# A change to a kernel

A Trainium2 kernel in raw Bass for eight cores. Each change is traced through the code before it is run; then its result is given, and at the end why.

## The inputs

The reference program's inputs, by name, type and shape, before any split over the cores:

~~~text
L0_attn_x: float32 [4, 4096, 1024]
L0_attn_wq: float32 [1024, 1024]
L0_attn_wk: float32 [256, 1024]
L0_attn_wv: float32 [256, 1024]
L0_attn_wo: float32 [1024, 1024]
L0_attn_q_norm_w: float32 [64]
L0_attn_k_norm_w: float32 [64]
L0_ffn_W_r: float32 [1024, 1024]
L0_ffn_W_k: float32 [1024, 1024]
L0_ffn_W_v: float32 [1024, 1024]
L0_ffn_mu_r: float32 [1024]
L0_ffn_mu_k: float32 [1024]
~~~

## The kernel

This version passes the check below. Parts that the changes do not touch are left out, as marked.

~~~python
import numpy as np
import concourse.bass as bass
import concourse.mybir as mybir
from concourse.bass_utils import run_bass_kernel_spmd
F32 = mybir.dt.float32
AF = mybir.ActivationFunctionType
ALU = mybir.AluOpType
D = 1024
NCH = 8
NH = 16
HD = 64
B, L = 4, 4096
CORE_T = 2048
HALO = 16
TILE = 512
NT = CORE_T // TILE
TT = TILE + HALO
BLOCKS = [(0, 112), (112, 112), (224, 112), (336, 112), (448, 64)]
NSTEP = 2 * len(BLOCKS)
NU = 11
NLOAD = 22
NEG = -1e30
SHIFT = 8.0
def _consts():
    c = {}
    sl = np.array([2.0 ** (-0.5 * (h + 1)) for h in range(NH)], dtype=np.float64)
    m = np.full((128, 2, 2, 4, 112), NEG, dtype=np.float64)
    for i in range(112):
        for j in range(i, i + 17):
            for pair in range(2):
                for par in range(2):
                    for r in range(4):
                        m[j, pair, par, r, i] = sl[2 * pair + par + 4 * r] * (j - i - 16) - SHIFT
    c["mask"] = m.astype(np.float32).reshape(128, 1792)
    p = np.arange(128)
    c["blk"] = ((p[:, None] // 64) == (p[None, :] // 64)).astype(np.float32) / 64.0
    selq = np.zeros((128, 64), dtype=np.float32)
    selqt = np.zeros((128, 256), dtype=np.float32)
    for par in range(2):
        for half in range(2):
            selq[64 * half:64 * half + 64, 32 * par + 2 * par + half] = 1.0 / 64.0
            for j in range(4):
                selqt[32 * j + 2 * par + half, 128 * par + 64 * half:128 * par + 64 * half + 64] = 1.0
    c["selq"], c["selqt"] = selq, selqt
    return c
QA11, QA12, QA22, QS3, QS1, QS2, QS4 = range(7)
KQ, QM, QL, F0, F1, R0, R1, O0, O1, W0, W1 = range(NU)
XN, XK, XR, AT, KA = range(5)
PROD = [XN, XN, XN, XK, XK, XR, XR, AT, AT, KA, KA]
LOADS = [[0, 1], [2, 3], [4], [6, 7], [8, 9], [10, 11], [12, 13], [14, 15], [16, 17], [18, 19], [20, 21]]
VLOAD = 5
def build_program():
    nc = bass.Bass("TRN2", target_bir_lowering=False, dynamic_dma_scratch_size=1024)
    xin = nc.dram_tensor("xin", [D, CORE_T + HALO], F32, kind="ExternalInput").ap()
    yout = nc.dram_tensor("yout", [D, CORE_T], F32, kind="ExternalOutput").ap()
    w_all = nc.dram_tensor("w_all", [NLOAD * 128, 2048], F32, kind="ExternalInput").ap()
    c_mask = nc.dram_tensor("c_mask", [128, 1792], F32, kind="ExternalInput").ap()
    c_blk = nc.dram_tensor("c_blk", [128, 128], F32, kind="ExternalInput").ap()
    c_selq = nc.dram_tensor("c_selq", [128, 64], F32, kind="ExternalInput").ap()
    c_selqt = nc.dram_tensor("c_selqt", [128, 256], F32, kind="ExternalInput").ap()
    c_vec = nc.dram_tensor("c_vec", [128, 32], F32, kind="ExternalInput").ap()
    sb = lambda name, shape: nc.alloc_sbuf_tensor(name, shape, F32).ap()
    pm = lambda name, shape: nc.alloc_psum_tensor(name, shape, F32).ap()
# ... lines 64 to 72 left out
    u2buf = sb("u2buf", [128, 512])
    u3buf = sb("u3buf", [128, 512])
    kbuf = sb("kbuf", [128, 2 * TT])
    vbuf = sb("vbuf", [128, 5 * 256])
    pbuf = sb("pbuf", [128, 2 * 1024])
    rden = sb("rden", [128, 448])
    ksq = sb("ksq", [128, 2 * TILE])
    khs = sb("khs", [128, 2 * HALO])
    bhd = sb("bhd", [128, 4 * HALO])
    qstd = sb("qstd", [128, TILE])
    sumx = sb("sumx", [128, TT])
    sumsq = sb("sumsq", [128, TT])
    lna = sb("lna", [128, TT])
    lnb = sb("lnb", [128, TT])
    mask = sb("mask", [128, 1792])
    blk = sb("blk", [128, 128])
    selq = sb("selq", [128, 64])
    selqt = sb("selqt", [128, 256])
    vec = sb("vec", [128, 32])
    onesd = sb("onesd", [128, 128])
    ones64 = sb("ones64", [128, 64])
    psS = pm("psS", [128, 1024])
    psN = pm("psN", [128, 512])
    psO = pm("psO", [128, 512])
    psD = [pm("psD0", [128, 512]), pm("psD1", [128, 512]), pm("psD2", [128, 512]), pm("psD3", [128, 512])]
    SCALE, EPS_LN, EPS_RMS, ZERO, FIRST = (vec[:, i:i + 1] for i in range(5))
    QNW, KNW = vec[:, 5:6], vec[:, 6:7]
    MUR = [vec[:, 8 + i:9 + i] for i in range(NCH)]
    MUK = [vec[:, 16 + i:17 + i] for i in range(NCH)]
    v3 = lambda ap, n: ap.rearrange("p (c t) -> p c t", t=n)
    ch = lambda buf, ci: buf[:, TILE * ci: TILE * ci + TILE]
    xnc = lambda ci, lo, n: xn[:, TT * ci + lo: TT * ci + lo + n]
    xn3, xry3, xkr3, kact3, qbuf3 = v3(xn, TT), v3(xry, TILE), v3(xkr, TILE), v3(kact, TILE), v3(qbuf, TILE)
    kbuf3, ct3, mask4 = v3(kbuf, TT), v3(pbuf, TILE), v3(mask, 448)
    RAW = {XN: xn3[:, :, HALO:TT], XK: xkr3, XR: xry3, AT: qbuf3, KA: kact3}
    def tparts(tt, prod):
        t4 = tbufs[(5 * tt + prod) % 2].rearrange("p (k c t) -> p k c t", k=4, c=4)
        t3 = t4[:, 2] if prod == XN else RAW[prod][:, 0:4, 256:512]
        return t4[:, 0], t4[:, 1], t3, t4[:, 3]
    sqparts = [kact, tbufs[1]]
    def quarter(j, row, col):
        tok = slice(256 * col, 256 * col + 256)
        if j == KQ:
            ktok = slice(HALO + 256 * col, HALO + 256 * col + 256)
            return [(0, 256, kbuf3[:, row:row + 1, ktok]), (256, 512, qbuf3[:, 4 * row:4 * row + 1, tok])]
        if j == QM:
            return [(0, 512, qbuf3[:, 4 * row + 1:4 * row + 3, tok])]
        if j == QL:
            return [(0, 256, qbuf3[:, 4 * row + 3:4 * row + 4, tok])]
        if j in (F0, F1):
            return [(0, 512, kact3[:, 4 * row + 2 * (j - F0):4 * row + 2 * (j - F0) + 2, tok])]
        if j in (R0, R1):
            return [(0, 512, xkr3[:, 4 * row + 2 * (j - R0):4 * row + 2 * (j - R0) + 2, tok])]
        return [(0, 512, ct3[:, 2 * row:2 * row + 2, tok])]
    width = lambda j: 256 * len(LOADS[j])
    sem = lambda name: nc.semaphore(name).__enter__()
    s_const, s_vec, s_init, s_x = sem("const"), sem("vec"), sem("init"), sem("x")
    s_x0 = [[sem("x0h%dc%d" % (h, i)) for i in range(NCH)] for h in range(2)]
    s_wa, s_sumx = sem("wa"), sem("sumx")
    s_w = [sem("w0"), sem("w1"), sem("w2"), sem("w3")]
    s_s12, s_s34 = sem("s12"), sem("s34")
    s_free = [sem("free%d" % i) for i in range(4)]
    s_p1, s_p6, s_p2, s_p7, s_p4, s_p3 = (sem(n) for n in ("p1", "p6", "p2", "p7", "p4", "p3"))
    s_p1c, s_u2, s_u3, s_c22, s_c11 = (sem(n) for n in ("p1c", "u2", "u3", "c22", "c11"))
    s_t = sem("tparts")
    s_xsq, s_sums, s_stat = sem("xsq"), sem("sums"), sem("stat")
    s_msq, s_var, s_std, s_xn = sem("msq"), sem("var"), sem("std"), sem("xn")
    s_lnsq, s_lnadd = sem("lnsq"), sem("lnadd")
    s_ksq, s_kss, s_kstd, s_kn = sem("ksq"), sem("kss"), sem("kstd"), sem("kn")
    s_bhd, s_kh, s_khsq, s_khss, s_khstd = sem("bhd"), sem("kh"), sem("khsq"), sem("khss"), sem("khstd")
    s_qsq, s_qss, s_qstd, s_qrec = sem("qsq"), sem("qss"), sem("qstd"), sem("qrec")
    s_bc, s_bco, s_qn = sem("bc"), sem("bco"), sem("qn")
    s_vmm, s_v, s_halo, s_xk, s_xr = sem("vmm"), sem("v"), sem("halo"), sem("xk"), sem("xr")
    s_s, s_mask, s_exp, s_pv, s_att = sem("s"), sem("mask"), sem("exp"), sem("pv"), sem("att")
    s_kact, s_r = sem("kact"), sem("r")
    s_xres, s_post, s_y = sem("xres"), sem("post"), sem("y")
    PARTS = [(0, HALO + 256), (HALO + 256, 256)]
    PART_PS = [(psS[:, 0:HALO + 256], psS[:, 512:768 + HALO]), (psN[:, 0:256], psO[:, 0:256])]
    order = []
    for tt in range(NT):
        for j in range(NU):
            order += [("G1", tt, j), ("G2", tt, j), ("G3", tt, j)]
            if j == QL:
                order += [("V", tt, g) for g in range(5)] + [("BC", tt, c) for c in (0, 2, 4, 6)]
    BANK = {job: (i % 4, i // 4) for i, job in enumerate(order)}
    def sync_program(e):
        def load_w(tt, pos):
            n = NLOAD * tt + pos
            dst = wslots[n % 4][:, 0:2048]
            e.dma_start(out=dst, in_=w_all[128 * pos:128 * pos + 128, :]).then_inc(s_w[n % 4], 16)
        xin3 = xin.rearrange("(c p) t -> p c t", p=128)
        yout3 = yout.rearrange("(c p) t -> p c t", p=128)
        for h, (lo, n) in enumerate(PARTS):
            for ci in range(NCH):
# ... lines 167 to 179 left out
        for tt in range(NT):
# ... lines 181 to 232 left out
    def tensor_program(e):
        def bank(job):
            b, n = BANK[job]
            if n > 0:
                e.wait_ge(s_free[b], n)
            return psD[b]
        def product(tt, j, group, quad, rhs, first):
            ps = psD[BANK[group, tt, j][0]]
            for i, pos in enumerate(LOADS[j]):
                slot = wslots[(NLOAD * tt + pos) % 4]
                for c in range(4):
                    mm = e.matmul(ps[:, 256 * i:256 * i + 256],
                                  slot[:, 512 * quad + 128 * c:512 * quad + 128 * c + 128], rhs[:, c, :],
                                  start=(first and i == 0 and c == 0), stop=(c == 3), skip_group_check=True)
            return mm
        def front(tt, j):
            prod = PROD[j]
            bank(("G1", tt, j))
            if tt == 0 and j == KQ:
                e.wait_ge(s_wa, 32)
            else:
                for pos in LOADS[j]:
                    n = NLOAD * tt + pos
                    e.wait_ge(s_w[n % 4], 16 * (n // 4 + 1))
            if j == KQ:
                e.wait_ge(s_xn, 2 * tt + 1)
            elif j == F0:
                e.wait_ge(s_xk, tt + 1)
            elif j == R0:
                e.wait_ge(s_xr, tt + 1)
            elif j == O0:
                e.wait_ge(s_att, NSTEP * tt + NSTEP)
            elif j == W0:
                e.wait_ge(s_kact, 4 * tt + 4)
            product(tt, j, "G1", QA11, RAW[prod][:, 0:4, 0:256], True).then_inc(s_p1, 1)
        def weighed(tt, j):
            return (NLOAD - 1) * tt + LOADS[j][-1] + (1 if j <= QL else 0)
        def p6(tt, j):
            t = 4 * (5 * tt + PROD[j])
            bank(("G2", tt, j))
            e.wait_ge(s_s12, weighed(tt, j))
            e.wait_ge(s_t, t + 2)
            product(tt, j, "G2", QS2, tparts(tt, PROD[j])[1], True).then_inc(s_p6, 1)
        def p5(tt, j):
            bank(("G3", tt, j))
            product(tt, j, "G3", QS1, tparts(tt, PROD[j])[0], True)
        def p2(tt, j):
            if j == KQ:
                e.wait_ge(s_xn, 2 * tt + 2)
            e.wait_ge(s_p1c, NU * tt + j + 1)
            product(tt, j, "G1", QA12, RAW[PROD[j]][:, 4:8, 0:256], False).then_inc(s_p2, 1)
        def p7(tt, j):
            e.wait_ge(s_u2, NU * tt + j + 1)
            e.wait_ge(s_t, 4 * (5 * tt + PROD[j]) + 3)
            e.wait_ge(s_s34, weighed(tt, j))
            product(tt, j, "G2", QS3, tparts(tt, PROD[j])[2], False).then_inc(s_p7, 1)
        def p4(tt, j):
            e.wait_ge(s_u3, NU * tt + j + 1)
            e.wait_ge(s_t, 4 * (5 * tt + PROD[j]) + 4)
            product(tt, j, "G2", QA22, tparts(tt, PROD[j])[3], False).then_inc(s_p4, 1)
        def p3(tt, j):
            e.wait_ge(s_c22, NU * tt + j + 1)
            product(tt, j, "G3", QS4, RAW[PROD[j]][:, 4:8, 256:512], False).then_inc(s_p3, 1)
        def values_mm(tt, g):
            qoff, qlen = BLOCKS[g]
            ps = bank(("V", tt, g))
            n = NLOAD * tt + VLOAD
            wv = wslots[n % 4]
            if g == 0:
                e.wait_ge(s_w[n % 4], 16 * (n // 4 + 1))
            for ci in range(NCH):
                mm = e.matmul(ps[0:qlen + HALO, 0:256], xnc(ci, qoff, qlen + HALO),
                              wv[:, 256 * ci:256 * ci + 256], start=(ci == 0), stop=(ci == NCH - 1))
            mm.then_inc(s_vmm, 1)
        def scores(tt, st):
            qoff, qlen = BLOCKS[st // 2]
            kw, pair = qlen + HALO, st % 2
            if st == 0:
                e.wait_ge(s_qn, 8 * tt + 8)
                e.wait_ge(s_kn, tt + 1)
            if tt + st > 0:
                e.wait_ge(s_mask, NSTEP * tt + st)
            for par in range(2):
                q4 = qbuf3[64 * par:64 * par + 64, pair:8:2, qoff:qoff + qlen]
                mm = e.matmul(psS[0:kw, 512 * par:512 * par + 4 * qlen],
                              kbuf[64 * par:64 * par + 64, TT * pair + qoff:TT * pair + qoff + kw],
                              q4, start=True, stop=True)
            mm.then_inc(s_s, 1)
        def weigh(tt, st):
            qoff, qlen = BLOCKS[st // 2]
            kw, pair = qlen + HALO, st % 2
            e.wait_ge(s_exp, NSTEP * tt + st + 1)
            if st == 0:
                e.wait_ge(s_v, tt + 1)
            if tt + st > 0:
                e.wait_ge(s_att, NSTEP * tt + st)
            for par in range(2):
                p4 = pbuf[0:kw, 1024 * (st % 2) + 448 * par:1024 * (st % 2) + 448 * par + 4 * qlen]
                e.matmul(psN[64 * par:64 * par + 64, 0:4 * qlen],
                         vbuf[0:kw, 256 * (st // 2) + 128 * pair + 64 * par:256 * (st // 2) + 128 * pair + 64 * par + 64],
                         p4, start=True, stop=True)
            for par in range(2):
                p4 = pbuf[0:kw, 1024 * (st % 2) + 448 * par:1024 * (st % 2) + 448 * par + 4 * qlen]
                mm = e.matmul(psO[64 * par:64 * par + 64, 0:4 * qlen], ones64[0:kw, :],
                              p4, start=True, stop=True)
            mm.then_inc(s_pv, 1)
        def attend(tt, st):
            if st + 1 < NSTEP:
                scores(tt, st + 1)
            weigh(tt, st)
        e.wait_ge(s_init, 1)
        for h, (lo, n) in enumerate(PARTS):
            for ci in range(NCH):
                e.wait_ge(s_xsq, NCH * h + ci + 1)
                e.matmul(PART_PS[h][1], onesd[:, :], sqparts[h][:, n * ci:n * ci + n],
                         start=(ci == 0), stop=(ci == NCH - 1))
            e.wait_ge(s_sumx, h + 1)
            e.matmul(PART_PS[h][0], onesd[:, :], sumx[:, lo:lo + n], start=True, stop=True).then_inc(s_stat, 1)
        front(0, KQ)
        for tt in range(NT):
            if tt == 0:
                p2(tt, KQ)
                slot = wslots[0]
                e.wait_ge(s_bhd, 1)
                for i, (quad, rhs) in enumerate(((QA11, xn3[:, 0:4, 0:HALO]), (QA12, xn3[:, 4:8, 0:HALO]))):
                    for c in range(4):
                        e.matmul(psN[:, 0:HALO], slot[:, 512 * quad + 128 * c:512 * quad + 128 * c + 128],
                                 rhs[:, c, :], start=(i == 0 and c == 0), stop=(i == 1 and c == 3))
                e.wait_ge(s_s12, 1)
                for i, (quad, rhs) in enumerate(((QS1, xn3[:, 0:4, 0:HALO]), (QA22, v3(bhd, HALO)))):
                    for c in range(4):
                        mm = e.matmul(psO[:, 0:HALO], slot[:, 512 * quad + 128 * c:512 * quad + 128 * c + 128],
                                      rhs[:, c, :], start=(i == 0 and c == 0), stop=(i == 1 and c == 3))
                mm.then_inc(s_kh, 1)
            p6(tt, KQ)
            p5(tt, KQ)
# ... lines 369 to 371 left out
            front(tt, QM)
            p4(tt, KQ)
            p3(tt, KQ)
            if tt == 0:
# ... lines 376 to 378 left out
            for ko in range(2):
                e.wait_ge(s_ksq, tt + 1)
                e.matmul(psS[:, 512 * ko:512 * ko + 512], blk[:, :], ch(ksq, ko),
                         start=True, stop=True).then_inc(s_kss, 1)
            if tt == 0:
                e.wait_ge(s_khsq, 1)
                e.matmul(psN[:, 0:2 * HALO], blk[:, :], khs[:, :], start=True, stop=True).then_inc(s_khss, 1)
            p2(tt, QM)
            p7(tt, QM)
            front(tt, QL)
            p4(tt, QM)
            p3(tt, QM)
            p6(tt, QL)
# ... lines 392 to 394 left out
            values_mm(tt, 0)
            p4(tt, QL)
            p3(tt, QL)
            values_mm(tt, 1)
            e.wait_ge(s_qsq, 3 * tt + 3)
            if tt == 0:
                e.wait_ge(s_khstd, 1)
            for par in range(2):
                for i in range(4):
                    mm = e.matmul(psN[32 * i:32 * i + 32, :], selq[:, 32 * par:32 * par + 32],
                                  ch(kact, 2 * i + par), start=(par == 0), stop=(par == 1))
            mm.then_inc(s_qss, 1)
            for g in range(2, 5):
                values_mm(tt, g)
            e.wait_ge(s_qrec, tt + 1)
            for i in range(4):
                ps = bank(("BC", tt, 2 * i))
                e.matmul(ps[:, :], selqt[32 * i:32 * i + 32, 0:128], qstd[32 * i:32 * i + 32, :],
                         start=True, stop=True).then_inc(s_bc, 1)
            e.wait_ge(s_kstd, tt + 1)
            for i in range(4):
                ps = [psS[:, 0:512], psS[:, 512:1024], psN[:, :], psO[:, :]][i]
                e.matmul(ps, selqt[32 * i:32 * i + 32, 128:256], qstd[32 * i:32 * i + 32, :],
                         start=True, stop=True).then_inc(s_bco, 1)
            front(tt, F0)
            p6(tt, F0)
# ... lines 421 to 426 left out
            attend(tt, 1)
            p4(tt, F0)
            p3(tt, F0)
            attend(tt, 2)
# ... lines 431 to 436 left out
            front(tt, R0)
            p4(tt, F1)
            attend(tt, 5)
            p3(tt, F1)
# ... lines 441 to 447 left out
            attend(tt, 8)
            p4(tt, R0)
            p3(tt, R0)
            attend(tt, 9)
# ... lines 452 to 455 left out
            front(tt, O0)
            p4(tt, R1)
            p3(tt, R1)
            p6(tt, O0)
# ... lines 460 to 463 left out
            if tt + 1 < NT:
                e.wait_ge(s_sums, tt + 1)
                e.matmul(psN[:, :], onesd[:, :], sumx[:, HALO:TT], start=True, stop=True)
                e.matmul(psO[:, :], onesd[:, :], sumsq[:, HALO:TT], start=True, stop=True).then_inc(s_stat, 1)
            p4(tt, O0)
            p3(tt, O0)
            for j in (O1, W0, W1):
# ... lines 471 to 476 left out
                elif tt + 1 < NT:
                    front(tt + 1, KQ)
                p4(tt, j)
                p3(tt, j)
    def vector_program(e):
        def bcast(row, n):
            return row.unsqueeze(1).broadcast_to([128, n, row.shape[1]])
        def u2(tt, j):
            w, n = width(j), NU * tt + j
            e.drain()
            e.wait_ge(s_p6, n + 1)
            e.wait_ge(s_p1c, n + 1)
            e.tensor_tensor(u2buf[:, 0:w], psD[BANK["G2", tt, j][0]][:, 0:w], p1bufs[n % 2][:, 0:w],
                            op=ALU.add).then_inc(s_u2, 1)
        def u3(tt, j):
            w, n = width(j), NU * tt + j
            e.drain()
            e.wait_ge(s_p7, n + 1)
            e.tensor_tensor(u3buf[:, 0:w], psD[BANK["G2", tt, j][0]][:, 0:w], p1bufs[n % 2][:, 0:w],
                            op=ALU.add).then_inc(s_u3, 1)
            e.drain()
            for lo, hi, dst in quarter(j, 1, 1):
                op = e.tensor_tensor(dst, v3(psD[BANK["G3", tt, j][0]][:, lo:hi], 256), v3(u3buf[:, lo:hi], 256),
                                     op=ALU.add)
            op.then_inc(s_c22, 1)
        def c21(tt, j):
            n, b = NU * tt + j, BANK["G2", tt, j][0]
            e.wait_ge(s_p4, n + 1)
            for lo, hi, dst in quarter(j, 1, 0):
                op = e.tensor_tensor(dst, v3(psD[b][:, lo:hi], 256), v3(p1bufs[n % 2][:, lo:hi], 256), op=ALU.add)
            op.then_inc(s_free[b], 1)
        def c12(tt, j):
            n, b = NU * tt + j, BANK["G3", tt, j][0]
            e.wait_ge(s_p3, n + 1)
            for lo, hi, dst in quarter(j, 0, 1):
                op = e.tensor_tensor(dst, v3(psD[b][:, lo:hi], 256), v3(u2buf[:, lo:hi], 256), op=ALU.add)
            op.then_inc(s_free[b], 1)
        def t12(tt, prod):
            raw, (t1, t2, _, _) = RAW[prod], tparts(tt, prod)
            e.tensor_tensor(t1, raw[:, 0:4, 256:512], raw[:, 0:4, 0:256], op=ALU.subtract).then_inc(s_t, 1)
            e.drain()
            e.tensor_tensor(t2, raw[:, 4:8, 256:512], t1, op=ALU.subtract).then_inc(s_t, 1)
        def t3(tt, prod):
            raw = RAW[prod]
            e.tensor_tensor(tparts(tt, prod)[2], raw[:, 4:8, 256:512], raw[:, 0:4, 256:512],
                            op=ALU.subtract).then_inc(s_t, 1)
        def t4(tt, prod):
            _, t2, _, t4_ = tparts(tt, prod)
            e.drain()
            e.tensor_tensor(t4_, RAW[prod][:, 4:8, 0:256], t2, op=ALU.subtract).then_inc(s_t, 1)
        def shift_diff(c):
            e.tensor_tensor(xry3[:, c:c + 2, :], xn3[:, c:c + 2, HALO:TT], xn3[:, c:c + 2, HALO - 1:TT - 1],
                            op=ALU.subtract)
        def mix(dst, mu, ci):
            return e.scalar_tensor_tensor(ch(dst, ci), ch(xry, ci), mu[ci], xnc(ci, HALO - 1, TILE),
                                          op0=ALU.mult, op1=ALU.add)
        def k_reciprocal(i):
            e.reciprocal(ksq[:, 256 * i:256 * i + 256], ksq[:, 256 * i:256 * i + 256])
        def v_copy(tt, g):
            b, n = BANK["V", tt, g]
            kw = BLOCKS[g][1] + HALO
            e.wait_ge(s_vmm, 5 * tt + g + 1)
            e.tensor_copy(vbuf[0:kw, 256 * g:256 * g + 256], psD[b][0:kw, 0:256]).then_inc(s_free[b], 1)
        def add_mask(tt, st):
            qlen = BLOCKS[st // 2][1]
            kw, pair = qlen + HALO, st % 2
            e.wait_ge(s_s, NSTEP * tt + st + 1)
            if NSTEP * tt + st >= 2:
                e.wait_ge(s_pv, NSTEP * tt + st - 1)
            if st < 2 and tt > 0:
                e.wait_ge(s_post, 10 * tt)
            for par in range(2):
                sc = v3(psS[0:kw, 512 * par:512 * par + 4 * qlen], qlen)
                mk = v3(mask[0:kw, 896 * pair + 448 * par:896 * pair + 448 * par + 448], 112)[:, :, 0:qlen]
                pb = v3(pbuf[0:kw, 1024 * (st % 2) + 448 * par:1024 * (st % 2) + 448 * par + 4 * qlen], qlen)
                op = e.scalar_tensor_tensor(pb, sc, SCALE[0:kw, :], mk, op0=ALU.mult, op1=ALU.add)
            op.then_inc(s_mask, 1)
        def normalise(tt, st):
            qoff, qlen = BLOCKS[st // 2]
            e.wait_ge(s_pv, NSTEP * tt + st + 1)
            e.reciprocal(rden[:, 0:4 * qlen], psO[:, 0:4 * qlen])
            e.drain()
            e.tensor_tensor(qbuf3[:, st % 2:8:2, qoff:qoff + qlen], v3(psN[:, 0:4 * qlen], qlen),
                            v3(rden[:, 0:4 * qlen], qlen), op=ALU.mult).then_inc(s_att, 1)
        def post_o(tt, j):
            if j == O0:
                e.wait_ge(s_xres, 16 * (tt + 1))
            e.drain()
            for row in range(2):
                y = xry3[:, 4 * row + 2 * (j - O0):4 * row + 2 * (j - O0) + 2, :]
                e.tensor_tensor(y, y, ct3[:, 2 * row:2 * row + 2, :], op=ALU.add).then_inc(s_post, 1)
        def post_w(tt, j, row, lo, hi):
            e.wait_ge(s_r, 4 * tt + 4)
            e.wait_ge(s_c11, 4 * tt + 2 + j - W0 + 1)
            e.drain()
            st = slice(4 * row + 2 * (j - W0), 4 * row + 2 * (j - W0) + 2)
            c = ct3[:, 2 * row:2 * row + 2, lo:hi]
            e.tensor_tensor(c, c, xkr3[:, st, lo:hi], op=ALU.mult)
            e.drain()
            e.tensor_tensor(xry3[:, st, lo:hi], xry3[:, st, lo:hi], c, op=ALU.add).then_inc(s_post, 1)
        def sums_x(i):
            x3, s3 = xn3[:, :, HALO:TT], v3(ksq, TILE)
            if i == 0:
                e.tensor_tensor(s3, x3[:, 0:2, :], x3[:, 2:4, :], op=ALU.add)
            elif i < 3:
                e.drain()
                e.tensor_tensor(s3, s3, x3[:, 2 + 2 * i:4 + 2 * i, :], op=ALU.add)
            else:
                e.drain()
                e.tensor_tensor(sumx[:, HALO:TT], ch(ksq, 0), ch(ksq, 1), op=ALU.add)
        def ln_variance(n, ps, lo, hi):
            e.wait_ge(s_msq, n)
            e.scalar_tensor_tensor(lnb[:, lo:hi], ps, EPS_LN, lna[:, lo:hi],
                                   op0=ALU.add, op1=ALU.subtract).then_inc(s_var, 1)
        def ln_centre(c0, c1, ps, lo, hi):
            x = xn3[:, c0:c1, lo:hi]
            e.tensor_tensor(x, x, bcast(ps, c1 - c0), op=ALU.subtract)
        def ln_reciprocal(n, lo, hi):
            e.wait_ge(s_std, n)
            e.reciprocal(lnb[:, lo:hi], lna[:, lo:hi])
        def ln_scale(c0, c1, lo, hi):
            x = xn3[:, c0:c1, lo:hi]
            return e.tensor_tensor(x, x, bcast(lnb[:, lo:hi], c1 - c0), op=ALU.mult)
        e.memset(onesd[:, :], 1.0 / float(D))
        e.memset(ones64[:, :], 1.0).then_inc(s_init, 1)
        e.wait_ge(s_vec, 16)
        (l0, n0), (l1, n1) = PARTS
        ln_variance(1, PART_PS[0][1], 0, n0)
        ln_centre(0, 4, PART_PS[0][0], 0, n0)
        ln_centre(4, 8, PART_PS[0][0], 0, n0)
        ln_reciprocal(1, 0, n0)
        ln_variance(2, PART_PS[1][1], l1, TT)
        e.drain()
        ln_scale(0, 4, 0, n0).then_inc(s_xn, 1)
        ln_scale(4, 8, 0, n0).then_inc(s_xn, 1)
        ln_centre(0, 8, PART_PS[1][0], l1, TT)
        e.drain()
        e.tensor_tensor(v3(bhd, HALO), xn3[:, 4:8, 0:HALO], xn3[:, 0:4, 0:HALO], op=ALU.subtract).then_inc(s_bhd, 1)
        ln_reciprocal(2, l1, TT)
        e.drain()
        ln_scale(0, 8, l1, TT)
        e.drain()
        t12(0, XN)
        t3(0, XN)
        t4(0, XN)
        for tt in range(NT):
# ... lines 623 to 656 left out
            if tt == 0:
# ... lines 658 to 660 left out
                e.scalar_tensor_tensor(kbuf3[:, :, 0:HALO], kbuf3[:, :, 0:HALO], KNW,
                                       v3(khs, HALO), op0=ALU.mult, op1=ALU.mult)
            e.drain()
            e.scalar_tensor_tensor(kbuf3[:, :, HALO:TT], kbuf3[:, :, HALO:TT], KNW,
                                   v3(ksq, TILE), op0=ALU.mult, op1=ALU.mult).then_inc(s_kn, 1)
            v_copy(tt, 2)
            e.wait_ge(s_qstd, tt + 1)
# ... lines 668 to 670 left out
            v_copy(tt, 4)
            e.drain().then_inc(s_v, 1)
            for i in range(4):
                b = BANK["BC", tt, 2 * i][0]
                e.wait_ge(s_bc, 4 * tt + i + 1)
                e.scalar_tensor_tensor(ch(qbuf, 2 * i), ch(qbuf, 2 * i), QNW, psD[b][:, :],
                                       op0=ALU.mult, op1=ALU.mult).then_inc(s_free[b], 1)
            e.drain().then_inc(s_qn, 4)
            for i in range(4):
                ps = [psS[:, 0:512], psS[:, 512:1024], psN[:, :], psO[:, :]][i]
                e.wait_ge(s_bco, 4 * tt + i + 1)
                e.scalar_tensor_tensor(ch(qbuf, 2 * i + 1), ch(qbuf, 2 * i + 1), QNW, ps,
                                       op0=ALU.mult, op1=ALU.mult).then_inc(s_qn, 1)
            t3(tt, XK)
            t4(tt, XK)
            u2(tt, F0)
            add_mask(tt, 0)
            mix(xry, MUR, 0)
            mix(xry, MUR, 1)
            add_mask(tt, 1)
            normalise(tt, 0)
            u3(tt, F0)
            add_mask(tt, 2)
            normalise(tt, 1)
            c21(tt, F0)
            mix(xry, MUR, 2)
            mix(xry, MUR, 3)
            c12(tt, F0)
            add_mask(tt, 3)
            normalise(tt, 2)
            u2(tt, F1)
            mix(xry, MUR, 4)
            mix(xry, MUR, 5)
            add_mask(tt, 4)
            normalise(tt, 3)
            mix(xry, MUR, 6)
            mix(xry, MUR, 7).then_inc(s_xr, 1)
            e.drain()
            e.tensor_copy(xn3[:, :, 0:HALO], xn3[:, :, TILE:TT]).then_inc(s_halo, 1)
            u3(tt, F1)
            add_mask(tt, 5)
            normalise(tt, 4)
            t12(tt, XR)
            c21(tt, F1)
            add_mask(tt, 6)
            normalise(tt, 5)
            t3(tt, XR)
            t4(tt, XR)
            c12(tt, F1)
            u2(tt, R0)
            add_mask(tt, 7)
            normalise(tt, 6)
            add_mask(tt, 8)
            normalise(tt, 7)
            u3(tt, R0)
            add_mask(tt, 9)
            normalise(tt, 8)
            c21(tt, R0)
            c12(tt, R0)
            normalise(tt, 9)
            u2(tt, R1)
            e.drain()
            t12(tt, AT)
            t3(tt, AT)
            u3(tt, R1)
            if tt + 1 < NT:
                e.wait_ge(s_x, 16 * (tt + 1))
                for i in range(4):
                    sums_x(i)
            else:
                t4(tt, AT)
            c21(tt, R1)
            if tt + 1 < NT:
                e.wait_ge(s_lnsq, 2 * tt + 1)
                e.drain()
                e.tensor_tensor(ksq[:, :], pbuf[:, 0:1024], pbuf[:, 1024:2048], op=ALU.add).then_inc(s_lnadd, 1)
            c12(tt, R1)
            if tt + 1 < NT:
                e.wait_ge(s_lnsq, 2 * tt + 2)
                e.tensor_tensor(pbuf[:, 0:1024], pbuf[:, 0:1024], pbuf[:, 1024:2048], op=ALU.add)
                e.drain()
                e.tensor_tensor(ksq[:, :], ksq[:, :], pbuf[:, 0:1024], op=ALU.add)
            u2(tt, O0)
            if tt + 1 < NT:
# ... lines 755 to 761 left out
            if tt + 1 < NT:
                ln_variance(tt + 3, psO[:, :], HALO, TT)
            t4(tt, KA)
            c12(tt, O0)
# ... lines 766 to 768 left out
            if tt + 1 < NT:
                ln_centre(0, 4, psN[:, :], HALO, TT)
                ln_reciprocal(tt + 3, HALO, TT)
            u3(tt, O1)
            if tt + 1 < NT:
                ln_centre(4, 8, psN[:, :], HALO, TT)
            c21(tt, O1)
            c12(tt, O1)
# ... lines 777 to 797 left out
    def scalar_program(e):
        def p1_copy(tt, j):
            w, n = width(j), NU * tt + j
            e.wait_ge(s_p1, n + 1)
            e.copy(p1bufs[n % 2][:, 0:w], psD[BANK["G1", tt, j][0]][:, 0:w]).then_inc(s_p1c, 1)
        def c11(tt, j):
            n, b = NU * tt + j, BANK["G1", tt, j][0]
            e.wait_ge(s_p2, n + 1)
            if j == O0 and tt + 1 < NT:
                e.wait_ge(s_sums, tt + 1)
            if j > O0:
                e.wait_ge(s_post, 10 * tt + (2, 4, 7)[j - O1])
            for lo, hi, dst in quarter(j, 0, 0):
                op = e.copy(dst, v3(psD[b][:, lo:hi], 256))
            op.then_inc(s_free[b], 1)
            if j >= O0:
                e.drain().then_inc(s_c11, 1)
        def finished(tt, j):
            b, n = BANK["G3", tt, j]
            e.wait_ge(s_free[b], n + 1)
            e.drain()
        def exps(tt, st):
            qlen = BLOCKS[st // 2][1]
            kw = qlen + HALO
            e.wait_ge(s_mask, NSTEP * tt + st + 1)
            pb = v3(pbuf[0:kw, 1024 * (st % 2):1024 * (st % 2) + 896], 448)[:, :, 0:4 * qlen]
            bias = FIRST if tt == 0 and st < 2 else ZERO
            e.activation(pb, pb, AF.Exp, bias=bias[0:kw, :]).then_inc(s_exp, 1)
        def square_relu(tt, j):
            finished(tt, j)
            for row in range(2):
                k = kact3[:, 4 * row + 2 * (j - F0):4 * row + 2 * (j - F0) + 2, :]
                e.activation(k, k, AF.Relu)
                e.drain()
                e.activation(k, k, AF.Square).then_inc(s_kact, 1)
        def sigmoid(tt, j):
            finished(tt, j)
            for row in range(2):
                r = xkr3[:, 4 * row + 2 * (j - R0):4 * row + 2 * (j - R0) + 2, :]
                e.activation(r, r, AF.Sigmoid).then_inc(s_r, 1)
        def ln_square(n, ps, lo, hi):
            e.wait_ge(s_stat, n)
            e.activation(lna[:, lo:hi], ps, AF.Square).then_inc(s_msq, 1)
        def ln_std(n, lo, hi):
            e.wait_ge(s_var, n)
            e.activation(lna[:, lo:hi], lnb[:, lo:hi], AF.Sqrt).then_inc(s_std, 1)
        for h, (lo, n) in enumerate(PARTS):
            for ci in range(NCH):
                e.wait_ge(s_x0[h][ci], 16)
# ... lines 847 to 855 left out
        for tt in range(NT):
            c11(tt, KQ)
            p1_copy(tt, QM)
            finished(tt, KQ)
            e.activation(v3(ksq, TILE), kbuf3[:, :, HALO:TT], AF.Square).then_inc(s_ksq, 1)
            if tt == 0:
                e.wait_ge(s_kh, 1)
                for ko in range(2):
                    ps = (psN, psO)[ko]
                    e.copy(kbuf[:, TT * ko:TT * ko + HALO], ps[:, 0:HALO])
                    op = e.activation(khs[:, HALO * ko:HALO * ko + HALO], ps[:, 0:HALO], AF.Square)
                op.then_inc(s_khsq, 1)
            e.activation(kact3[:, 0:8:4, :], qbuf3[:, 0:8:4, :], AF.Square).then_inc(s_qsq, 1)
            c11(tt, QM)
            e.wait_ge(s_kss, 2 * tt + 2)
            e.activation(ksq[:, :], psS[:, :], AF.Sqrt, bias=EPS_RMS).then_inc(s_kstd, 1)
            if tt == 0:
                e.wait_ge(s_khss, 1)
                e.activation(khs[:, :], psN[:, 0:2 * HALO], AF.Sqrt, bias=EPS_RMS).then_inc(s_khstd, 1)
            p1_copy(tt, QL)
            finished(tt, QM)
            for row in range(2):
                st = slice(4 * row + 1, 4 * row + 3)
                op = e.activation(kact3[:, st, :], qbuf3[:, st, :], AF.Square)
            op.then_inc(s_qsq, 1)
            c11(tt, QL)
            finished(tt, QL)
            e.activation(kact3[:, 3:8:4, :], qbuf3[:, 3:8:4, :], AF.Square).then_inc(s_qsq, 1)
            e.wait_ge(s_qss, tt + 1)
            e.activation(qstd[:, :], psN[:, :], AF.Sqrt, bias=EPS_RMS).then_inc(s_qstd, 1)
            p1_copy(tt, F0)
            exps(tt, 0)
            c11(tt, F0)
            exps(tt, 1)
            p1_copy(tt, F1)
            exps(tt, 2)
            exps(tt, 3)
            square_relu(tt, F0)
            exps(tt, 4)
            c11(tt, F1)
            exps(tt, 5)
            p1_copy(tt, R0)
            exps(tt, 6)
            square_relu(tt, F1)
            exps(tt, 7)
            c11(tt, R0)
            exps(tt, 8)
            p1_copy(tt, R1)
            exps(tt, 9)
            sigmoid(tt, R0)
            if tt + 1 < NT:
                e.wait_ge(s_s, NSTEP * tt + NSTEP)
                e.copy(kbuf3[:, :, 0:HALO], kbuf3[:, :, TILE:TT])
                e.wait_ge(s_x, 16 * (tt + 1))
                e.wait_ge(s_pv, NSTEP * tt + NSTEP)
                e.activation(v3(pbuf, TILE), xn3[:, 0:4, HALO:TT], AF.Square).then_inc(s_lnsq, 1)
            c11(tt, R1)
            p1_copy(tt, O0)
            if tt + 1 < NT:
                e.wait_ge(s_lnadd, tt + 1)
                e.activation(v3(pbuf, TILE), xn3[:, 4:8, HALO:TT], AF.Square).then_inc(s_lnsq, 1)
            sigmoid(tt, R1)
            c11(tt, O0)
            p1_copy(tt, O1)
            if tt + 1 < NT:
                ln_square(tt + 3, psN[:, :], HALO, TT)
                ln_std(tt + 3, HALO, TT)
            c11(tt, O1)
            p1_copy(tt, W0)
            c11(tt, W0)
            p1_copy(tt, W1)
            c11(tt, W1)
            if tt + 1 < NT:
                p1_copy(tt + 1, KQ)
    def gpsimd_program(e):
        def weight_sums(n, first, second):
            a11, a12, a22, a21, s1, s2, s4 = (wslots[n % 4][:, 512 * i:512 * i + 512] for i in range(7))
            if first:
                e.tensor_tensor(s1, a21, a22, op=ALU.add)
                e.drain()
                e.tensor_tensor(s2, s1, a11, op=ALU.subtract).then_inc(s_s12, 1)
            if second:
                e.tensor_tensor(a21, a11, a21, op=ALU.subtract)
                e.drain()
                e.tensor_tensor(s4, a12, s2, op=ALU.subtract).then_inc(s_s34, 1)
# ... lines 941 to 950 left out
        for n in range(2):
            e.wait_ge(s_w[n], 16)
            weight_sums(n, True, False)
        for n in range(2):
            weight_sums(n, False, True)
        for tt in range(NT):
            for pos in range(2 if tt == 0 else 0, NLOAD):
# ... lines 958 to 960 left out
                e.wait_ge(s_w[n % 4], 16 * (n // 4 + 1))
                weight_sums(n, True, True)
    with nc.Block() as block:
        block.sync(sync_program)
# ... lines 965 to 969 left out
_NC_CACHE = [None]
def kernel(L0_attn_x, L0_attn_wq, L0_attn_wk, L0_attn_wv, L0_attn_wo,
# ... lines 972 to 974 left out
    def units(w, half):
        w = np.asarray(w, dtype=np.float32)
        out = []
        for u in range(half // 128):
            quads = [w[r * half + 128 * u:r * half + 128 * u + 128, 512 * c:512 * c + 512]
                     for r, c in ((0, 0), (0, 1), (1, 1), (1, 0))]
            q = np.stack([a.T.reshape(4, 128, 128) for a in quads])
            out.append(q.transpose(2, 0, 1, 3).reshape(128, 2048))
        return out
# ... lines 984 to 989 left out
    for c in range(8):
# ... lines 991 to 1001 left out
        vec[:, 5] = np.tile(np.asarray(L0_attn_q_norm_w, dtype=np.float32), 2)
        vec[:, 6] = np.tile(np.asarray(L0_attn_k_norm_w, dtype=np.float32), 2)
# ... lines 1004 to 1020 left out
~~~

## The check

Each version is built for the chip and then run in the instruction-level simulator with its race detector on. The run must end, and the outputs must be finite and agree with the reference within bounds. A version can fail by a data race, a semaphore race, a deadlock, NaN or inf, wrong values, a read of memory that it has not written, or a refusal by the build. The simulator fills memory that was never written with NaN and refuses most reads of bytes that still belong to an earlier tile. The race detector takes semaphore waits and drains, with what follows from them, as order. Queue order serves between TensorE's matmuls and transposes, except in the row-tile case below; on another engine it does not order a compute instruction's write after an earlier compute instruction's read, whatever the distance. It also counts as data races, when nothing orders them, two engines on one PSUM bank and 32-partition quadrant, reads included; two matmuls from different row tiles of one tiling mode into one bank and quadrant; and two Pool instructions in which different Q7 cores both read or both write the same 16 partitions, the cores being counted from each operand's start partition. A wait on an engine's compute instruction covers its earlier compute instructions. Most reads of SBUF or PSUM bytes last written under another tensor's name are refused, padding included.

## Change 1, to the kernel above

~~~diff
--- before.py
+++ after.py
@@ -16,7 +16,8 @@
 NT = CORE_T // TILE
 TT = TILE + HALO
 BLOCKS = [(0, 112), (112, 112), (224, 112), (336, 112), (448, 64)]
-NSTEP = 2 * len(BLOCKS)
+NB = len(BLOCKS)
+NSTEP = 2 * NB
 NU = 11
 NLOAD = 22
 NEG = -1e30
@@ -90,7 +91,7 @@
     selqt = sb("selqt", [128, 256])
     vec = sb("vec", [128, 32])
     onesd = sb("onesd", [128, 128])
-    ones64 = sb("ones64", [128, 64])
+    ones32 = sb("ones32", [128, 32])
     psS = pm("psS", [128, 1024])
     psN = pm("psN", [128, 512])
     psO = pm("psO", [128, 512])
@@ -143,6 +144,7 @@
     s_qsq, s_qss, s_qstd, s_qrec = sem("qsq"), sem("qss"), sem("qstd"), sem("qrec")
     s_bc, s_bco, s_qn = sem("bc"), sem("bco"), sem("qn")
     s_vmm, s_v, s_halo, s_xk, s_xr = sem("vmm"), sem("v"), sem("halo"), sem("xk"), sem("xr")
+    s_ncopy, s_den = sem("ncopy"), sem("den")
     s_s, s_mask, s_exp, s_pv, s_att = sem("s"), sem("mask"), sem("exp"), sem("pv"), sem("att")
     s_kact, s_r = sem("kact"), sem("r")
     s_xres, s_post, s_y = sem("xres"), sem("post"), sem("y")
@@ -261,7 +263,7 @@
             elif j == R0:
                 e.wait_ge(s_xr, tt + 1)
             elif j == O0:
-                e.wait_ge(s_att, NSTEP * tt + NSTEP)
+                e.wait_ge(s_att, NB * tt + NB)
             elif j == W0:
                 e.wait_ge(s_kact, 4 * tt + 4)
             product(tt, j, "G1", QA11, RAW[prod][:, 0:4, 0:256], True).then_inc(s_p1, 1)
@@ -325,17 +327,23 @@
             if st == 0:
                 e.wait_ge(s_v, tt + 1)
             if tt + st > 0:
-                e.wait_ge(s_att, NSTEP * tt + st)
+                e.wait_ge(s_ncopy, NSTEP * tt + st)
             for par in range(2):
                 p4 = pbuf[0:kw, 1024 * (st % 2) + 448 * par:1024 * (st % 2) + 448 * par + 4 * qlen]
-                e.matmul(psN[64 * par:64 * par + 64, 0:4 * qlen],
-                         vbuf[0:kw, 256 * (st // 2) + 128 * pair + 64 * par:256 * (st // 2) + 128 * pair + 64 * par + 64],
-                         p4, start=True, stop=True)
-            for par in range(2):
-                p4 = pbuf[0:kw, 1024 * (st % 2) + 448 * par:1024 * (st % 2) + 448 * par + 4 * qlen]
-                mm = e.matmul(psO[64 * par:64 * par + 64, 0:4 * qlen], ones64[0:kw, :],
+                mm = e.matmul(psN[64 * par:64 * par + 64, 0:4 * qlen],
+                              vbuf[0:kw, 256 * (st // 2) + 128 * pair + 64 * par:256 * (st // 2) + 128 * pair + 64 * par + 64],
                               p4, start=True, stop=True)
             mm.then_inc(s_pv, 1)
+            if pair == 1:
+                if tt + st > 1:
+                    e.wait_ge(s_att, NB * tt + st // 2)
+                for par in range(2):
+                    for k in range(2):
+                        g = 32 * (2 * par + k)
+                        mm = e.matmul(psO[g:g + 32, 0:4 * qlen], ones32[0:kw, :],
+                                      pbuf[0:kw, 1024 * k + 448 * par:1024 * k + 448 * par + 4 * qlen],
+                                      start=True, stop=True)
+                mm.then_inc(s_den, 1)
         def attend(tt, st):
             if st + 1 < NSTEP:
                 scores(tt, st + 1)
@@ -541,8 +549,8 @@
             qlen = BLOCKS[st // 2][1]
             kw, pair = qlen + HALO, st % 2
             e.wait_ge(s_s, NSTEP * tt + st + 1)
-            if NSTEP * tt + st >= 2:
-                e.wait_ge(s_pv, NSTEP * tt + st - 1)
+            if tt + st > 1:
+                e.wait_ge(s_den, NB * tt + st // 2)
             if st < 2 and tt > 0:
                 e.wait_ge(s_post, 10 * tt)
             for par in range(2):
@@ -551,13 +559,18 @@
                 pb = v3(pbuf[0:kw, 1024 * (st % 2) + 448 * par:1024 * (st % 2) + 448 * par + 4 * qlen], qlen)
                 op = e.scalar_tensor_tensor(pb, sc, SCALE[0:kw, :], mk, op0=ALU.mult, op1=ALU.add)
             op.then_inc(s_mask, 1)
-        def normalise(tt, st):
-            qoff, qlen = BLOCKS[st // 2]
-            e.wait_ge(s_pv, NSTEP * tt + st + 1)
+        def normalise(tt, b):
+            qoff, qlen = BLOCKS[b]
+            e.wait_ge(s_den, NB * tt + b + 1)
+            e.wait_ge(s_ncopy, NSTEP * tt + 2 * b + 2)
             e.reciprocal(rden[:, 0:4 * qlen], psO[:, 0:4 * qlen])
             e.drain()
-            e.tensor_tensor(qbuf3[:, st % 2:8:2, qoff:qoff + qlen], v3(psN[:, 0:4 * qlen], qlen),
-                            v3(rden[:, 0:4 * qlen], qlen), op=ALU.mult).then_inc(s_att, 1)
+            for k in range(2):
+                for row in range(0, 128, 32):
+                    g = 64 * (row // 64) + 32 * k
+                    q = qbuf3[row:row + 32, k:8:2, qoff:qoff + qlen]
+                    op = e.tensor_tensor(q, q, v3(rden[g:g + 32, 0:4 * qlen], qlen), op=ALU.mult)
+            op.then_inc(s_att, 1)
         def post_o(tt, j):
             if j == O0:
                 e.wait_ge(s_xres, 16 * (tt + 1))
@@ -598,7 +611,7 @@
             x = xn3[:, c0:c1, lo:hi]
             return e.tensor_tensor(x, x, bcast(lnb[:, lo:hi], c1 - c0), op=ALU.mult)
         e.memset(onesd[:, :], 1.0 / float(D))
-        e.memset(ones64[:, :], 1.0).then_inc(s_init, 1)
+        e.memset(ones32[:, :], 1.0).then_inc(s_init, 1)
         e.wait_ge(s_vec, 16)
         (l0, n0), (l1, n1) = PARTS
         ln_variance(1, PART_PS[0][1], 0, n0)
@@ -688,46 +701,41 @@
             mix(xry, MUR, 0)
             mix(xry, MUR, 1)
             add_mask(tt, 1)
-            normalise(tt, 0)
             u3(tt, F0)
             add_mask(tt, 2)
-            normalise(tt, 1)
+            normalise(tt, 0)
             c21(tt, F0)
             mix(xry, MUR, 2)
             mix(xry, MUR, 3)
             c12(tt, F0)
             add_mask(tt, 3)
-            normalise(tt, 2)
             u2(tt, F1)
             mix(xry, MUR, 4)
             mix(xry, MUR, 5)
             add_mask(tt, 4)
-            normalise(tt, 3)
+            normalise(tt, 1)
             mix(xry, MUR, 6)
             mix(xry, MUR, 7).then_inc(s_xr, 1)
             e.drain()
             e.tensor_copy(xn3[:, :, 0:HALO], xn3[:, :, TILE:TT]).then_inc(s_halo, 1)
             u3(tt, F1)
             add_mask(tt, 5)
-            normalise(tt, 4)
             t12(tt, XR)
             c21(tt, F1)
             add_mask(tt, 6)
-            normalise(tt, 5)
+            normalise(tt, 2)
             t3(tt, XR)
             t4(tt, XR)
             c12(tt, F1)
             u2(tt, R0)
             add_mask(tt, 7)
-            normalise(tt, 6)
             add_mask(tt, 8)
-            normalise(tt, 7)
+            normalise(tt, 3)
             u3(tt, R0)
             add_mask(tt, 9)
-            normalise(tt, 8)
             c21(tt, R0)
             c12(tt, R0)
-            normalise(tt, 9)
+            normalise(tt, 4)
             u2(tt, R1)
             e.drain()
             t12(tt, AT)
@@ -823,6 +831,10 @@
             pb = v3(pbuf[0:kw, 1024 * (st % 2):1024 * (st % 2) + 896], 448)[:, :, 0:4 * qlen]
             bias = FIRST if tt == 0 and st < 2 else ZERO
             e.activation(pb, pb, AF.Exp, bias=bias[0:kw, :]).then_inc(s_exp, 1)
+        def take(tt, st):
+            qoff, qlen = BLOCKS[st // 2]
+            e.wait_ge(s_pv, NSTEP * tt + st + 1)
+            e.copy(qbuf3[:, st % 2:8:2, qoff:qoff + qlen], v3(psN[:, 0:4 * qlen], qlen)).then_inc(s_ncopy, 1)
         def square_relu(tt, j):
             finished(tt, j)
             for row in range(2):
@@ -886,22 +898,32 @@
             p1_copy(tt, F0)
             exps(tt, 0)
             c11(tt, F0)
+            take(tt, 0)
             exps(tt, 1)
             p1_copy(tt, F1)
+            take(tt, 1)
             exps(tt, 2)
+            take(tt, 2)
             exps(tt, 3)
             square_relu(tt, F0)
+            take(tt, 3)
             exps(tt, 4)
             c11(tt, F1)
+            take(tt, 4)
             exps(tt, 5)
             p1_copy(tt, R0)
+            take(tt, 5)
             exps(tt, 6)
             square_relu(tt, F1)
+            take(tt, 6)
             exps(tt, 7)
             c11(tt, R0)
+            take(tt, 7)
             exps(tt, 8)
             p1_copy(tt, R1)
+            take(tt, 8)
             exps(tt, 9)
+            take(tt, 9)
             sigmoid(tt, R0)
             if tt + 1 < NT:
                 e.wait_ge(s_s, NSTEP * tt + NSTEP)
~~~

### Trace

1. The diff, in order.
- `NB = 5` is named; `NSTEP` stays 10.
- `ones64` [128,64] becomes `ones32` [128,32].
- Semaphores `s_ncopy` and `s_den` are added.
- `front` for O0 waits `s_att` at `NB * tt + NB`.
- `weigh`: the psN matmuls now carry `s_pv`. For `pair == 1`, four 32-column matmuls write psO quadrants g = 0, 32, 64, 96 and increment `s_den`.
- `add_mask` waits `s_den` in place of `s_pv`.
- `normalise` goes per block: a reciprocal of psO into `rden`, then eight 32-partition multiplies of `qbuf` by `rden`, both in SBUF.
- The memset now writes `ones32`.
- Vector order: ten normalises become five.
- Scalar: `take` copies psN to `qbuf` and increments `s_ncopy`; ten calls are added.

2. `ones32`. The memset covers all of [128,32] and carries `s_init`; the tensor program begins with `e.wait_ge(s_init, 1)`. The only use is `ones32[0:kw, :]`, kw at most 128. It is written before its first read, under its own name, and no use of `ones64` remains in the printed lines.

3. Denominator layout. For par 0, k 0 and 1 go to g = 0 and 32; for par 1, to g = 64 and 96. Each output is 32 partitions by at most 448 columns, inside one bank. All four contract from partition 0, as one row tile with different column tiles, so TensorE queue order serves. In `normalise`, row 0 and row 32 belong to par 0 and take g = 32k; rows 64 and 96 take 64 + 32k. Values match: head half par, pair k.

4. psN reuse. `weigh` at st waits `s_ncopy >= NSTEP * tt + st`, the count after the copy of step st−1. At tt=0, st=0 there is no wait, but the scores already waited `s_qn >= 8`, which covers the vector reads of psN and psO. At tt=1, st=0 the wait is 10, and the later psN users are ordered through `s_qn` again. Scalar and TensorE do not meet on psN here.

5. psO reuse. At tt=0, st=1 there is no `s_att` wait and no earlier normalise. At st=3, `s_att >= 1`; at st=9, `s_att >= 4`; at tt=1, st=1, `s_att >= 5`. Each names the normalise before it, and the increment sits on the last multiply, later than the reciprocal. The bank is free each time.

6. `add_mask` and pbuf. At tt=0, st=2 and 3 need `s_den >= 1`, which follows block 0's four reads of both pbuf halves. st=8 needs 4. At tt=1, st=0 the test `tt + st > 1` is false, but `s_post >= 10` applies, and that follows O and W products issued after the block-4 matmuls. The vector side is covered.

7. Could the later `s_den` count deadlock? At st=2: `add_mask` needs weigh 1, which needs exp 2 and ncopy 1. `take(0)` stands before `exps(1)` and needs pv 1 from weigh 0, which needs exp 1, and that needs mask 1. At st=4: den 2 comes from weigh 3, needing exp 4, ncopy 3 and att 1; normalise 0 precedes in the vector queue, and `take(2)` precedes `exps(3)`. `take(3)` follows `square_relu(F0)`, whose `c12(F0)` precedes `add_mask(3)`. At st=8: den 4 from weigh 7 needs att 3, and normalise 2 stands earlier. normalise 4 needs `take(9)`, before `sigmoid(R0)`. Lines 421–426, 431–436 and 441–447 of the tensor program are left out; the printed lines show no cycle.

8. `take` writing `qbuf`. Its slice is the block's own tokens, and `s_pv` of st follows the scores of st on TensorE, so the query is read first. `normalise` waits `s_ncopy >= NSTEP * tt + 2 * b + 2`. Read, write and rewrite are ordered.

9. The other users of `s_pv`. After `sigmoid(tt, R0)` the scalar program has `e.wait_ge(s_pv, NSTEP * tt + NSTEP)` and then `e.activation(v3(pbuf, TILE), ...)`, writing all of pbuf. Before the change `s_pv` of step 9 followed the ones matmuls. Now it sits on the psN matmuls, and the block-4 matmuls reading pbuf come after it. Does another scalar wait cover them? `take(9)` waits the same `s_pv`. `finished(tt, R0)` waits for `c12(R0)`, which waits `s_p3`, issued before weigh 9. `s_s >= 10` comes from scores 9, earlier still. `s_x` comes from sync lines that are left out. On the printed lines nothing orders the Square's write after the four denominator reads at tt = 0, 1, 2: a data race.

10. The multiplies as instructions. `q = qbuf3[row:row + 32, ...]` and `rden[g:g + 32, ...]` are both SBUF inputs of a vector `tensor_tensor`. Trips:
- k=0: row 0 with g 0; row 32 with g 0; row 64 with g 64; row 96 with g 64.
- k=1: row 0 with g 32; row 32 with g 32; row 64 with g 96; row 96 with g 96.

Four of the eight pair inputs with different start partitions: (32,0), (96,64), (0,32), (64,96). The old multiply had psN as one input, and both inputs began at partition 0. The Trainium skill, on the Vector engine, says the compiler back end compares the start partitions of the SBUF inputs of `tensor_tensor` and refuses the instruction with an error when they differ; on the chip such an instruction may also hang together with a later one. No pointer scalar or PSUM operand exempts these four. They are emitted on every schedule, from `normalise(0, 0)` on.

11. Remaining operands. `take` reads PSUM on ScalarE and writes fp32 to SBUF, which is legal. The reciprocal reads psO alone and is followed by `e.drain()` before the multiplies; in-place `q` has identical input and output patterns.

12. Weighing. Two faults stand: the mismatched start partitions in `normalise`, independent of schedule and met when the kernel is built, and the unordered pbuf overwrite, met only once the kernel runs and partly dependent on unseen sync lines. The build comes first, so a refusal is forecast, with the data race as the next candidate if the build lets the operands through.

Verdict before the run: the build refuses it (chance of passing: 4 in 100).

### Result

The version failed with a data race.

~~~text
RaceCondition: Single-core race (core 0)
WRITE(pbuf) without proper synchronization with prior op READ(pbuf) which is PE instruction #466, but this WRITE is only synchronized with PE instructions through #465.
Prior Instruction I-891 :  PE Matmult out=[dt.float32@psO_set:[[512, 32], [1, 256]]] in=[dt.float32@pbuf_set:[[2048, 80], [1, 256]], dt.float32@ones32_set:[[32, 80], [1, 32]]] start_tensor_calc=True stop_tensor_calc=True tile_size=(128, 32) tile_position=(0, 0) 
Current Instruction I-5800 : ACT Activation out=[dt.float32@pbuf_set:[[2048, 128], [1, 2048]]] in=[dt.float32@xn_set+16:[[4224, 128], [528, 4], [1, 512]], 0, 1, 0] func=ActivationFunctionType.Square  update:S[lnsq]++1
~~~

## Trying a fix

Step 9 found this. I-891, PE #466, is block 4's first denominator matmul (`ones32`, g = 0); #465, step 9's last psN matmul, carries the `s_pv` count that Square I-5800 waits on. The Square must wait on block 4's `s_den`, carried by its last pbuf reader.

~~~diff
--- before.py
+++ after.py
@@ -930,5 +930,5 @@
                 e.copy(kbuf3[:, :, 0:HALO], kbuf3[:, :, TILE:TT])
                 e.wait_ge(s_x, 16 * (tt + 1))
-                e.wait_ge(s_pv, NSTEP * tt + NSTEP)
+                e.wait_ge(s_den, NB * tt + NB)
                 e.activation(v3(pbuf, TILE), xn3[:, 0:4, HALO:TT], AF.Square).then_inc(s_lnsq, 1)
             c11(tt, R1)
~~~

`s_den` reaches `NB * tt + NB` only at the last block-4 matmul, so all four reads precede the Square, and later vector writes of pbuf follow through `s_lnsq`. That matmul does not need `take(9)` of its own tile: it waits only on `s_exp`, `s_ncopy` and normalise 3, all earlier, so no cycle appears. The run reached the race detector, so the build let the unequal start partitions through. Left-out sync waits on changed counts, or drains lost with five normalises, could still show a hidden fault. Chance of passing: 85 in 100.

The patched version passed the check.

The run confirms that waiting on `s_den` ends the race and shows no second fault or deadlock; the patched version was not run on a chip. The patch cures the fault: the count comes from the last pbuf reader, and only the Square's overlap with the four denominator reads is given up. The four multiplies of step 10 with unequal start partitions remain.

## Why change 1 failed

A wait on a compute instruction's count covers that instruction and the earlier compute instructions of its engine, not later ones; the check's text says so of the earlier ones, and the message agrees. In the first kernel `s_pv` followed the `ones64` matmuls, so the scalar wait protected their reads of `pbuf`.

A chip could be harmed too: the Trainium skill's architecture page calls unsynchronised access by independent engines a real hazard, and denominators could be taken from squares.

The trace in hindsight. Step 9 found this race; step 12 ranked it below step 10's refusal, and that ranking was wrong. Step 10's arithmetic holds, but it assumed that this check's build applies the compiler back end's refusal. The build let the four multiplies through, and the patched version, which passed, keeps the same lines.

Step 10's hang remark was left unworked. Rows run 0, 32, 64, 96, then again, so each multiply after the first starts its first input in another quadrant than the one before it and is held by the model on the Vector engine's page. Each mismatched one is followed by a held one, so that model's hang does not arise between them.

Steps 9 and 12 left open what the sync lines behind `s_x` might order; the message shows that `s_x` did not supply the missing order.

To carry over. When an increment moves to an earlier instruction and later reads get a new semaphore, check every remaining wait on the old one, including those in unchanged lines that guard a buffer's reuse. A back-end refusal on a skill page is not proof that a simulator check's build makes it.
